# Patch-embedding vision transformer with ternary feed-forward and top-two expert mixture

A Trainium2 kernel in raw Bass, and a series of changes to it. Each change is traced through the code, then its result is given.

The kernel runs in phases: a patch embedding, a tower with two attention layers and a quantised feed-forward part, and a mixture of sixteen experts. Embedding and tower handle eight blocks of eight images in four trips, with two contexts whose PSUM banks are split four and four. In the expert phase the vector engine computes the routing, GPSIMD scatters each token's two copies into `xs_d`, and 26 trips of two 128-row tiles go through the selected expert's two matrices. The results are scattered into `weighted_d` and added to the base rows. Each engine has its own stream, and counted semaphores, whose waits inside the loops are scaled by the trip number, order the hand-overs between engines and DMAs.

## The inputs

The reference program's inputs, by name, type and shape:

~~~text
x: float32 [64, 3, 96, 96]
L0_tok_cls_token: float32 [1, 1, 256]
L0_tok_cls_pos_embedding: float32 [1, 1, 256]
L0_tok_ln1_g: float32 [768]
L0_tok_ln1_b: float32 [768]
L0_tok_W: float32 [768, 256]
L0_tok_bias: float32 [256]
L0_tok_ln2_g: float32 [256]
L0_tok_ln2_b: float32 [256]
L0_attn_wq: float32 [256, 256]
L0_attn_bq: float32 [256]
L0_attn_wk: float32 [256, 256]
L0_attn_bk: float32 [256]
L0_attn_wv: float32 [256, 256]
L0_attn_bv: float32 [256]
L0_attn_wp: float32 [256, 256]
L0_attn_bp: float32 [256]
L0_ffn_w1: float32 [1024, 256]
L0_ffn_conv_w: float32 [1024, 1, 3]
L0_ffn_conv_b: float32 [1024]
L0_ffn_w2: float32 [256, 1024]
L1_attn_Wq: float32 [256, 256]
L1_attn_bq: float32 [256]
L1_attn_Wk: float32 [256, 256]
L1_attn_bk: float32 [256]
L1_attn_Wv: float32 [256, 256]
L1_attn_bv: float32 [256]
L1_attn_Wo: float32 [256, 256]
L1_attn_bo: float32 [256]
L1_attn_rel_bias: float32 [257, 16]
L1_ffn_Wr: float32 [256, 16]
L1_ffn_br: float32 [16]
L1_ffn_W1: float32 [16, 256, 512]
L1_ffn_b1: float32 [16, 512]
L1_ffn_W2: float32 [16, 512, 256]
L1_ffn_b2: float32 [16, 256]
~~~

## The kernel

This version passes the check below. Parts that the changes do not touch are left out, as marked.

~~~python
from contextlib import ExitStack
import numpy as np
import concourse.bass as bass
from concourse import mybir
F32 = mybir.dt.float32
BF16 = mybir.dt.bfloat16
U32 = mybir.dt.uint32
I32 = mybir.dt.int32
ALU = mybir.AluOpType
ACT = mybir.ActivationFunctionType
AX = mybir.AxisListType
P = 128
B, C, IMG, PATCH = 64, 3, 96, 16
HP = IMG // PATCH
NP = HP * HP
T = NP + 1
D = 256
FP = C * PATCH * PATCH
KF = FP // P
H, DH = 16, 16
QH = 64 // DH
FH = 1024
MH = FH // P
E, EH = 16, 512
EPS = 1e-5
MAGIC = 1.5 * 2.0 ** 23
NI = 8
NB = B // NI
CTX = 2
ITERS = NB // CTX
NT = NI * T
J = 3
R = (NT + J - 1) // J
NTP = J * R
NPB = NI * NP
RP = NPB // J
NPAIR = NI // 2
HT = H * T
GH = 3
G = 6
GK = GH * T
PR = 64 + T
Y0 = 2 * PR
DV = DH + 1
COLS = NB * J
PAIRS = 2 * B * T
TILES = (PAIRS + E * (P - 1)) // P
SLOTS = TILES * P
NROWS = SLOTS + P
XW = D + 2
class Bag:
    pass
def phase(nc, fn, *args):
    with ExitStack() as c:
        used = []
        def sem(name):
            used.append(c.enter_context(nc.semaphore(name)))
            return used[-1]
# ... lines 59 to 62 left out
            def _(g):
                start = 0
                for i in range(1, len(numbers) + 1):
                    if i == len(numbers) or numbers[i] != numbers[i - 1] + 1:
                        g.sem_clear(range(numbers[start], numbers[i - 1] + 1))
                        start = i
def group_col(g):
    return GK * g if g < G - 1 else HT - GK
def build(nc, d, out):
    h0 = nc.dram_tensor("tokens_d", (B * T + P, D), F32, kind="Internal").ap()
    base_d = nc.dram_tensor("base_d", (COLS, R, D), F32, kind="Internal").ap()
    xs_d = nc.dram_tensor("xs_d", (NROWS, XW), F32, kind="Internal").ap()
    weighted_d = nc.dram_tensor("weighted_d", (2 * COLS * R + 2 * P, D), F32, kind="Internal").ap()
    b1_d = nc.dram_tensor("b1_d", (3, E * EH), BF16, kind="Internal").ap()
    b2_d = nc.dram_tensor("b2_d", (3, E * D), BF16, kind="Internal").ap()
    with ExitStack() as ctx:
        def sb(name, shape, dt=F32):
            return ctx.enter_context(nc.sbuf_tensor(name, shape, dt))
# ... lines 81 to 86 left out
        k.ps = ctx.enter_context(nc.psum_tensor("ps", [P, 8, 512], F32))
        with ExitStack() as tower_ctx:
            def sbt(name, shape, dt=F32):
                return tower_ctx.enter_context(nc.sbuf_tensor(name, shape, dt))
# ... lines 91 to 113 left out
def setup_embed(nc, ctx, sem, d, k, h0, xs_d, weighted_d, b1_d, b2_d):
    def sb(name, shape, dt=F32):
        return ctx.enter_context(nc.sbuf_tensor(name, shape, dt))
# ... lines 117 to 227 left out
    TCOLS = 2 * FH // ITERS
    def ternary(v, it):
        part = bass.ds(it * TCOLS, TCOLS)
        w_done = (k.w1[:, :, :].rearrange("p k n -> p (k n)"), k.w2[:, :, :].rearrange("p k n -> p (k n)"))
        for n in range(2):
            v.tensor_scalar(wq[n][:, part], wt[n][:, part], wscale[:, n:n + 1], MAGIC, ALU.mult, ALU.add)\
                .then_inc(wq_step, 1)
        v.wait_ge(wq_step, it * 6 + 5)
        for n in range(2):
            v.tensor_scalar(wq[n][:, part], wq[n][:, part], MAGIC, -1.0, ALU.subtract, ALU.max).then_inc(wq_step, 1)
        v.wait_ge(wq_step, it * 6 + 7)
        for n in range(2):
            v.tensor_scalar(w_done[n][:, part], wq[n][:, part], 1.0, None, ALU.min).then_inc(wq_step, 1)
    def start_tensor(t):
        t.wait_ge(ones_set, 3)
        t.wait_ge(gained, KF)
        for i in range(KF):
            mm = t.matmul(k.ps[:, 0, 0:D], mean_w[:, :], wc[:, i, 0:D], start=(i == 0), stop=(i == KF - 1))
# ... lines 246 to 267 left out
    NORM = 9
    PIECES = 10
# ... lines 270 to 275 left out
    with nc.Block() as block:
        @block.sync
        def _(sp):
            def load(c, it):
                sp.dma_start(c.x[:, :, :], d.x[:, bass.ds(it * (CTX * NPB) + c.s * NPB, NPB)]
                             .rearrange("(k p) n -> p k n", p=P)).then_inc(c.x_loaded, 16)
            start_loads(sp)
            for c in cs:
                load(c, 0)
            for dst, src in mid_loads:
                sp.dma_start(dst, src).then_inc(mid_loaded, 16)
            fill_dram(sp)
            def body(it, last, between=lambda: None):
                for c in cs:
                    if not last:
                        sp.wait_ge(c.prod_mm, it + 1)
                        load(c, it + 1)
                between()
                for c in cs:
                    sp.wait_ge(c.tok_done, it + 1)
                    for j in range(J):
                        for row, n, img, s in pieces(j):
                            sp.dma_start(h0[bass.ds(it * (CTX * NI * T) + ((c.s * NI + img) * T + 1 + s), n), :],
                                         c.tok[row:row + n, j, :]).then_inc(c.stored, 16)
            body(0, False, lambda: store_small(sp))
            with sp.Fori(1, ITERS - 1) as it:
                body(it, False)
            body(ITERS - 1, True)
            for c in cs:
                sp.wait_ge(c.stored, 16 * PIECES * ITERS)
            sp.wait_ge(filled, 16 * 3)
            sp.wait_ge(split_out, 16 * 6)
        @block.scalar
        def _(a):
            def square(c, it):
                a.wait_ge(c.x_loaded, it * 16 + 16)
                for i in range(KF):
                    a.activation(c.xx[:, i, :], c.x[:, i, :], ACT.Square).then_inc(c.squared, 1)
            square(cs[0], 0)
            for dst, src in late_loads:
                a.dma_start(dst, src).then_inc(late_loaded, 16)
            square(cs[1], 0)
            with a.Fori(1, ITERS) as it:
                for c in cs:
                    square(c, it)
            a.wait_ge(late_loaded, 16 * len(late_loads))
            for l in range(2):
                a.mul(k.attn[l].qb[:, :], k.attn[l].qb[:, :], DH ** -0.5).then_inc(q_scaled, 1)
        @block.tensor
        def _(t):
            def products(c, it, first):
                t.wait_ge(c.x_loaded, it * 16 + 16)
                if not first:
                    t.wait_ge(c.z_done, it)
                for j in range(J):
                    for i in range(KF):
                        t.matmul(ps[0:RP, 4 * c.s + j, 0:D + 1], c.x[:, i, RP * j:RP * j + RP], wc[:, i, :],
                                 start=(i == 0), stop=(i == KF - 1))
            def sum_squares(c, it):
                t.wait_ge(c.paired, it + 1)
                for j in range(J):
                    for i in range(KF // 2):
                        mm = t.matmul(ps[0:RP, 4 * c.s + 3, j:j + 1], c.xx[:, i, RP * j:RP * j + RP],
                                      k.ones[:, 0:1], start=(i == 0), stop=(i == KF // 2 - 1))
                mm.then_inc(c.prod_mm, 1)
            start_tensor(t)
            t.wait_ge(centred, 1)
            t.wait_ge(gained, KF + 1)
            products(cs[0], 0, True)
            sum_squares(cs[0], 0)
            products(cs[1], 0, True)
            t.wait_ge(centred, 2)
            t.wait_ge(wsum_done, 2)
            t.matmul(k.ps[:, 7, 0:2], k.ones[:, :], wsum[:, :], start=True, stop=True).then_inc(wsum_mm, 1)
            t.wait_ge(wq_step, 1)
            sum_squares(cs[1], 0)
            with t.Fori(1, ITERS) as it:
                for c in cs:
                    products(c, it, False)
                    sum_squares(c, it)
        @block.gpsimd
        def _(g):
            def pair(c, it, first):
                g.wait_ge(c.squared, it * KF + KF)
                g.tensor_tensor(c.xx[:, 0:KF // 2, :], c.xx[:, 0:KF // 2, :], c.xx[:, KF // 2:KF, :], ALU.add)\
                    .then_inc(c.paired, 1)
            def power(c, it, n):
                g.wait_ge(c.norm, it * NORM + (4, 7)[n])
                g.tensor_tensor(c.rstd[:, :], c.var[:, :], k.half[0:RP, :], ALU.pow).then_inc(c.powers, 1)
            def block_steps(c, it, first, then):
                power(c, it, 0)
                power(c, it, 1)
                then()
                g.wait_ge(c.norm, it * NORM + 9)
                if not first:
                    g.wait_ge(c.stored, it * (16 * PIECES))
                g.tensor_tensor(c.tok[:, :, :], c.z[:, :, :], pos[:, :, :], ALU.add).then_inc(c.tok_done, 1)
            a, b = cs
            start_gpsimd(g)
            pair(a, 0, True)
            g.wait_ge(pos_done, 1)
            block_steps(a, 0, True, lambda: pair(b, 0, True))
            block_steps(b, 0, True, lambda: pair(a, 1, False))
            reverse_rel(g)
            with g.Fori(1, ITERS - 1) as it:
                block_steps(a, it, False, lambda: pair(b, it, False))
                block_steps(b, it, False, lambda: pair(a, it + 1, False))
            last = ITERS - 1
            block_steps(a, last, False, lambda: pair(b, last, False))
            block_steps(b, last, False, lambda: None)
        @block.vector
        def _(v):
            def variance(c, it):
                sums = ps[0:RP, 4 * c.s:4 * c.s + J, D:D + 1].rearrange("p j o -> p (j o)")
                squares = ps[0:RP, 4 * c.s + 3, 0:J]
                v.wait_ge(c.prod_mm, it + 1)
                v.tensor_scalar(c.mean[:, :], sums, 1.0 / FP, None, ALU.mult).then_inc(c.norm, 1)
                v.wait_ge(c.norm, it * NORM + 1)
                v.scalar_tensor_tensor(c.mean[:, :], c.mean[:, :], -1.0, c.mean[:, :], ALU.mult, ALU.mult)\
                    .then_inc(c.norm, 1)
                v.wait_ge(c.norm, it * NORM + 2)
                v.scalar_tensor_tensor(c.var[:, :], squares, 1.0 / FP, c.mean[:, :], ALU.mult, ALU.add)\
                    .then_inc(c.norm, 1)
                v.wait_ge(c.norm, it * NORM + 3)
                v.tensor_scalar(c.var[:, :], c.var[:, :], EPS, None, ALU.add).then_inc(c.norm, 1)
            def project(c, it, first):
                v.wait_ge(c.powers, it * 2 + 1)
                if not first:
                    v.wait_ge(c.tok_done, it)
                for j in range(J):
                    zj = v.scalar_tensor_tensor(c.z[:, j, :], ps[0:RP, 4 * c.s + j, 0:D], c.rstd[:, j:j + 1],
                                                out_bias[:, :], ALU.mult, ALU.add)
                zj.then_inc(c.z_done, 1)
                v.wait_ge(c.z_done, it + 1)
                for j in range(J):
                    st = v.bn_stats(c.st[:, j, :], c.z[:, j, :])
                st.then_inc(c.norm, 1)
                v.wait_ge(c.norm, it * NORM + 5)
                v.nop(nofuse=True)
                for j in range(J):
                    mv = v.bn_aggr(c.mv[:, j, :], c.st[:, j, :])
                mv.then_inc(c.norm, 1)
                v.wait_ge(c.norm, it * NORM + 6)
                v.tensor_scalar(c.var[:, :], c.mv[:, :, 1:2].rearrange("p j o -> p (j o)"), EPS, None, ALU.add)\
                    .then_inc(c.norm, 1)
            def normalise(c, it):
                v.wait_ge(c.powers, it * 2 + 2)
                for j in range(J):
                    zj = v.tensor_scalar(c.z[:, j, :], c.z[:, j, :], c.mv[:, j, 0:1], c.rstd[:, j:j + 1],
                                         ALU.subtract, ALU.mult)
                zj.then_inc(c.norm, 1)
                v.wait_ge(c.norm, it * NORM + 8)
                v.tensor_tensor(c.z[:, :, :], c.z[:, :, :], g2[:, :].unsqueeze(1).broadcast_to([RP, J, D]), ALU.mult)\
                    .then_inc(c.norm, 1)
            start_vector(v)
            for c in cs:
                variance(c, 0)
                project(c, 0, True)
                if c.s == 0:
                    prepare_ternary(v)
                normalise(c, 0)
            small_vector(v)
            ternary(v, 0)
            with v.Fori(1, ITERS) as it:
                for c in cs:
                    variance(c, it)
                    project(c, it, False)
                    normalise(c, it)
                ternary(v, it)
def tower(nc, ctx, sem, k, h0, base_d, xs_d):
    def sb(name, shape, dt=F32):
        return ctx.enter_context(nc.sbuf_tensor("t_" + name, shape, dt))
    SIGNALS = dict(
# ... lines 449 to 454 left out
        yt_mm=8, yt=8, proj_mm=2, h_bias=2, h_attn=2,
        quant=7,
        xq_mm=1, xq=1, unit_mm=1, unit=1, hid_mm=8, hid=8, mid=8, left=8, right=8, silu=8, pad=1,
        hidt_mm=3, quant2=24,
        hq_mm=3, hq=3, out_mm=3, h_ffn=3,
        logit_mm=1, logit=1, xn_kept=1, base=1)
    filled = sem("filled_slots")
    cs = []
    for s in range(CTX):
        c = Bag()
        c.s, c.sem = s, {n: sem(f"{n}_{s}") for n in SIGNALS}
        c.ps = k.ps[:, 4 * s:4 * s + 4, :]
        c.h, c.hb, c.xh, c.qf = (sb(f"{n}{s}", [R, J, D]) for n in ("h", "hb", "xh", "qf"))
# ... lines 468 to 506 left out
    def wait(eng, c, it, name, n):
        eng.wait_ge(c.sem[name], it * SIGNALS[name] + n)
    images = "p (i t) -> p i t"
    img_bc = lambda table: table[:, :].unsqueeze(1).broadcast_to([P, NI, T])
    bft = lambda bank: bank.bitcast(BF16)
    LENGTH = dict(project0=30.0, attend0=38.0, ffn=50.0, project1=26.0, attend1=40.0)
    STAGES = tuple(LENGTH)
# ... lines 514 to 537 left out
    PAIR_SPAN = NPAIR + 2.5
    def sync_program(sp):
# ... lines 540 to 547 left out
        a, b = cs
        def body(it, first, last):
            for c in cs:
                if c is b and not first:
                    store(b, it - 1)
                if not last:
                    wait(sp, c, it, "h_bias", 1)
                    load(c, it + 1)
            store(a, it)
        load(a, 0)
        load(b, 0)
        for s in range(2):
            sp.dma_start(xs_d[0:SLOTS, :].rearrange("(a s p) n -> p s a n", s=2, p=P)[:, s, :, :],
                         k.filler[:, s:s + 1, :].broadcast_to([P, TILES // 2, XW])).then_inc(filled, 16)
        sp.dma_start(xs_d[SLOTS:NROWS, :], k.filler[:, 0, :]).then_inc(filled, 16)
        body(0, True, False)
        with sp.Fori(1, ITERS - 1) as it:
            body(it, False, False)
        body(ITERS - 1, False, True)
        store(b, ITERS - 1)
        sp.wait_ge(filled, 16 * 3)
        for c in cs:
            sp.wait_ge(c.sem["base_stored"], 16 * (ITERS + 1))
    def vector_program(v):
        for c in cs:
            v.memset(c.am2[:, :], 0.0).then_inc(c.sem["base_stored"], 16)
            v.memset(c.yt[:, :, NT:NTP], 0.0)
# ... lines 575 to 631 left out
        def bias_and_max(c, it, q):
# ... lines 633 to 638 left out
            v.tensor_tensor(by_bank(sc), c.ps[0:PR, 0:2, 0:HT // 2].rearrange("p r (f n) -> p r f n", f=2),
                            by_bank(k.attn[l].bias), ALU.add)\
                .then_inc(c.sem["biased"], 1)
            wait(v, c, it, "biased", q + 1)
            v.tensor_reduce(mx[0:PR, :], sc[0:PR, :].rearrange("p (h t) -> p h t", h=H), AX.X, ALU.max)\
                .then_inc(c.sem["row_max"], 1)
# ... lines 645 to 783 left out
    def gpsimd_program(g):
        def power(c, it, n):
            wait(g, c, it, "ln", 4 * n + 3)
            g.tensor_tensor(c.rstd[:, :], c.var[:, :], k.half[0:R, :], ALU.pow).then_inc(c.sem["ln_power"], 1)
        def add_bias(c, it, l):
            wait(g, c, it, "ln", 8 * l + 4)
# ... lines 790 to 831 left out
    def scalar_program(a):
        def evacuate_x(c, it, n):
            wait(a, c, it, "xt_mm", max(n, 1))
            a.activation(c.xt[:, :, :], c.ps[:, 0:2, 0:NTP], ACT.Copy).then_inc(c.sem["xt"], 1)
        def queries_keys(c, it, l):
            w = k.attn[l]
# ... lines 838 to 851 left out
        def exponent(c, it, q):
            wait(a, c, it, "shifted", q + 1)
            a.activation(c.sc2[0:PR, q % 2, :], c.sc2[0:PR, q % 2, :], ACT.Exp).then_inc(c.sem["prob"], 1)
        def evacuate_prob(c, it, q):
            wait(a, c, it, "probt_mm", q + 1)
            for b, (g, n) in enumerate(((0, 4), (4, 2))):
                src = c.ps[0:GK, 2 + b, 0:n * PR].rearrange("p (g t) -> p g t", g=n)
                pt = a.activation(c.pt[:, g:g + n, 0:PR], src, ACT.Copy)
            pt.then_inc(c.sem["probt"], 1)
        def evacuate_y(c, it, q):
            wait(a, c, it, "yt_mm", q + 1)
            p = q % NPAIR
            src = c.ps[:, 2, 0:2 * P].rearrange("p (f i t) -> p f i t", f=2, i=2)
            dst = c.yt[:, :, 2 * T * p:2 * T * (p + 1)].rearrange("p f (i t) -> p f i t", i=2)
            a.activation(dst, src[:, :, :, 0:T], ACT.Copy).then_inc(c.sem["yt"], 1)
        def ffn(c, it):
            yield 0.13
            wait(a, c, it, "xq_mm", 1)
            src = bft(c.ps[:, 0, :])[:, 0:2 * J * (R + 1)].rearrange("p (f j t) -> p f j t", f=2, j=J)
            a.activation(c.xq[:, :, :].rearrange("p f (j t) -> p f j t", j=J), src[:, :, :, 0:R], ACT.Copy)\
                .then_inc(c.sem["xq"], 1)
            wait(a, c, it, "unit_mm", 1)
            a.activation(c.unit, c.ps[:, 1, 0:NTP], ACT.Copy, scale=k.wunit[:, 0:1]).then_inc(c.sem["unit"], 1)
            for m in range(MH):
                yield 0.2 + 0.035 * m
# ... lines 877 to 883 left out
            for j in range(J):
                yield (0.67, 0.77, 0.91)[j]
                wait(a, c, it, "hq_mm", j + 1)
                src = bft(c.ps[:, 2 * (j % 2), :])[:, 0:MH * (R + 1)].rearrange("p (m t) -> p m t", m=MH)
                a.activation(c.hq[:, :, R * j:R * j + R], src[:, :, 0:R], ACT.Copy).then_inc(c.sem["hq"], 1)
        def stage(name, c, it):
            if name == "ffn":
# ... lines 891 to 913 left out
    def tensor_program(t):
        def transpose_x(c, it, n):
            wait(t, c, it, "ln", 4 * n + 4)
            for j in range(J):
                for f in range(2):
                    tr = t.transpose(c.ps[:, f, R * j:R * j + R], c.xh[:, j, P * f:P * f + P], k.ident[0:R, 0:R])
            tr.then_inc(c.sem["xt_mm"], 1)
        def project(c, which, l, f, bank):
            w = k.attn[l].w
# ... lines 923 to 943 left out
        def value_transposes(c, it, l):
            for q in range(4):
# ... lines 946 to 950 left out
                for i in range(2):
                    for f in range(2):
                        tr = t.transpose(c.ps[0:GK, (q + 2) % 4, D * i + P * f:D * i + P * f + P],
                                         c.vr[:, f, 2 * q + i, :, :].rearrange("p r t -> p (r t)"), k.ident[:, :])
                tr.then_inc(c.sem["vt_mm"], 1)
        def scores(c, it, q):
            l, p = divmod(q, NPAIR)
            if p == 0:
                wait(t, c, it, *(("rope_sum", 2) if l == 0 else ("q1", 2)))
                wait(t, c, it, "keys", 2 * l + 2)
                wait(t, c, it, "values", 4 * l + 4)
            else:
                wait(t, c, it, "biased", q)
            t.nop(nofuse=True)
            for f in range(2):
                for r in range(2):
                    for i in range(2):
                        rows = slice(64 * r, 64 * r + 64)
                        n = 2 * p + i
                        m = (64, T)[i]
                        mm = t.matmul(c.ps[64 * i:64 * i + m, r, QH * T * f:QH * T * (f + 1)],
                                      c.qt[rows, f, T * n:T * n + m],
                                      c.kd[rows, f, n, :, :].rearrange("p o t -> p (o t)"), start=True, stop=True,
                                      skip_group_check=True)
            mm.then_inc(c.sem["score_mm"], 1)
        def transpose_prob(c, it, q):
            wait(t, c, it, "prob", q + 1)
            if q % NPAIR:
                wait(t, c, it, "yt", q)
            for g in range(G):
                tr = t.transpose(c.ps[0:GK, 2 + g // 4, PR * (g % 4):PR * (g % 4 + 1)],
                                 c.sc2[0:PR, q % 2, group_col(g):group_col(g) + GK], k.ident[0:PR, 0:PR])
            tr.then_inc(c.sem["probt_mm"], 1)
        def weigh_values(c, it, q):
            wait(t, c, it, "probt", q + 1)
            t.nop(nofuse=True)
            for i in range(2):
# ... lines 988 to 991 left out
                    mm = t.matmul(c.ps[64 * i:64 * i + m, 3, Y0 + DV * h:Y0 + DV * (h + n)],
                                  c.pt[:, g, 64 * i:64 * i + m],
                                  c.v[:, 2 * (q % NPAIR) + i, h:h + n, :].rearrange("p h n -> p (h n)"),
                                  start=True, stop=True, skip_group_check=True)
            mm.then_inc(c.sem["pv_mm"], 1)
        def transpose_y(c, it, q):
            wait(t, c, it, "y", q + 1)
            for f in range(2):
                tr = t.transpose(c.ps[:, 2, P * f:P * f + PR], c.y[0:PR, P * f:P * f + P], k.ident[0:PR, 0:PR])
            tr.then_inc(c.sem["yt_mm"], 1)
        def output_projection(c, it, l):
            wait(t, c, it, "yt", NPAIR * (l + 1))
            dst = c.ps[0:R, 2:4, :].rearrange("p b n -> p (b n)")
            for j in range(J):
                for f in range(2):
# ... lines 1007 to 1009 left out
        def transpose_hidden(c, it, j):
# ... lines 1011 to 1018 left out
            for m in range(MH):
                tr = t.transpose(dst[:, P * m:P * m + P], c.a[:, m, R * j:R * j + R], k.ident[:, :])
            tr.then_inc(c.sem["hidt_mm"], 1)
        def ffn(c, it):
            yield 0.12
            wait(t, c, it, "quant", 7)
            dst = bft(c.ps[:, 0, :])
            for j in range(J):
                for f in range(2):
                    o = (R + 1) * (J * f + j)
                    tr = t.transpose(dst[:, o:o + R], c.qb[:, j, P * f:P * f + P], k.ident_bf[0:R, 0:R])
            tr.then_inc(c.sem["xq_mm"], 1)
            for j in range(J):
                mm = t.matmul(c.ps[:, 1, R * j:R * j + R], c.unit_in[:, j:j + 1].broadcast_to([R, P]),
# ... lines 1033 to 1051 left out
            for j in range(J):
# ... lines 1053 to 1055 left out
                for m in range(MH):
                    tr = t.transpose(dst[:, (R + 1) * m:(R + 1) * m + R], c.qb2[0:R, P * m:P * m + P],
                                     k.ident_bf[0:R, 0:R])
                tr.then_inc(c.sem["hq_mm"], 1)
                yield (0.69, 0.79, 0.93)[j]
                wait(t, c, it, "hq", j + 1)
# ... lines 1062 to 1114 left out
def experts(nc, ctx, sem, d, k, base_d, xs_d, weighted_d, b1_d, b2_d, out):
    def sb(name, shape, dt=F32):
        return ctx.enter_context(nc.sbuf_tensor(name, shape, dt))
    ew1 = sb("ew1", [P, E, 2, EH])
    ew2 = sb("ew2", [P, E, EH // P, D])
    eb1, eb2 = sb("eb1_rows", [3, E, EH], BF16), sb("eb2_rows", [3, E, D], BF16)
    ones_bf = sb("ones_bf", [P, P], BF16)
    tile_expert = sb("tile_expert", [1, TILES], I32)
    ew_loaded, eb_loaded = sem("ew_loaded"), sem("eb_loaded")
    ps = k.ps
    with ExitStack() as dctx:
        def sbd(name, shape, dt=F32):
            return dctx.enter_context(nc.sbuf_tensor(name, shape, dt))
        w1, w2 = sbd("weight1", [R, COLS]), sbd("weight2", [R, COLS])
        dest = [sbd("dest1", [R, COLS], U32), sbd("dest2", [R, COLS], U32)]
        row_ids = sbd("row_ids", [R, 2, COLS])
        scattered, tagged = [sem("scattered_first_half"), sem("scattered_second_half")], sem("rows_tagged")
        big = [R, COLS, E]
        pr, pr2, ta, tb = (sbd(n, big) for n in ("probs", "probs_rest", "tmp_a", "tmp_b"))
        oh = [sbd("choice1", big), sbd("choice2", big)]
        both = sbd("both", big, BF16)
        red, m1, m2, top = (sbd(n, [R, COLS]) for n in ("red", "m1", "m2", "top"))
        nt, na, nb_ = sbd("n_tiles", [R, E]), sbd("tiles_a", [R, E]), sbd("tiles_b", [R, E])
# ... lines 1138 to 1145 left out
        with nc.Block() as block:
            @block.sync
            def _(sp):
                for dst, src in tables:
                    sp.dma_start(dst, src).then_inc(t_loaded, 16)
                for n, (dst, src) in enumerate(((eb1, b1_d), (eb2, b2_d))):
                    sp.dma_start(dst[:, :, :].rearrange("i e n -> i (e n)"), src).then_inc(eb_loaded, 16)
                for e in range(E):
                    sp.dma_start(ew1[:, e, :, :], d.W1[e].rearrange("(k p) n -> p k n", p=P)).then_inc(ew_loaded, 16)
                for e in range(E):
                    sp.dma_start(ew2[:, e, :, :], d.W2[e].rearrange("(k p) n -> p k n", p=P)).then_inc(ew_loaded, 16)
            @block.scalar
            def _(a):
                a.wait_ge(step, 2)
                a.activation(pr[:, :, :], pr[:, :, :], ACT.Exp).then_inc(expo, 1)
            @block.tensor
            def _(t):
                t.wait_ge(t_loaded, 16 * len(tables))
                t.wait_ge(counted, 1)
                flat = both[:, :, :].rearrange("p c e -> p (c e)")
                t.matmul(ps[0:R, 0, 0:COLS * E], upto_bf[:, :], flat, start=True, stop=True).then_inc(counted, 1)
                t.matmul(ps[0:R, 1, 0:COLS * E], ones_bf[0:R, 0:R], flat, start=True, stop=True).then_inc(counted, 1)
            @block.vector
            def _(v):
                count = [0]
                def beside(instruction):
                    instruction.then_inc(step, 1)
                    count[0] += 1
                def did(instruction):
                    beside(instruction)
                    v.wait_ge(step, count[0])
                def over_e(table):
                    return table[:, :].unsqueeze(2).broadcast_to(big)
                def over_c(table):
                    return table[:, :].unsqueeze(1).broadcast_to(big)
                did(v.tensor_reduce(m1[:, :], k.logits[:, :, :], AX.X, ALU.max))
                did(v.tensor_tensor(pr[:, :, :], k.logits[:, :, :], over_e(m1), ALU.subtract))
                v.wait_ge(t_loaded, 16 * len(tables))
                beside(v.memset(ones_bf[:, :], 1.0))
                beside(v.tensor_copy(upto_bf[:, :], upto[:, :]))
# ... lines 1186 to 1193 left out
                    did(v.tensor_reduce(top[:, :], ta[:, :, :], AX.X, ALU.max))
                    did(v.tensor_tensor(oh[n][:, :, :], ta[:, :, :], over_e(top), ALU.is_ge))
                    if n == 0:
                        did(v.scalar_tensor_tensor(pr2[:, :, :].rearrange("p c e -> p (c e)"),
                                                   oh[0][:, :, :].rearrange("p c e -> p (c e)"), -2.0,
                                                   pr[:, :, :].rearrange("p c e -> p (c e)"), ALU.mult, ALU.add))
                beside(v.tensor_tensor(oh[0][:, :, :], oh[0][:, :, :], over_e(valid), ALU.mult))
                did(v.tensor_tensor(oh[1][:, :, :], oh[1][:, :, :], over_e(valid), ALU.mult))
                v.tensor_add(both[:, :, :], oh[0][:, :, :], oh[1][:, :, :]).then_inc(counted, 1)
                did(v.tensor_add(red[:, :], m1[:, :], m2[:, :]))
                did(v.tensor_scalar(red[:, :], red[:, :], 1e-9, None, ALU.max))
                did(v.reciprocal(red[:, :], red[:, :]))
                beside(v.tensor_mul(w1[:, :], m1[:, :], red[:, :]))
                did(v.tensor_mul(w2[:, :], m2[:, :], red[:, :]))
                v.wait_ge(counted, 3)
                did(v.tensor_copy(ta[:, :, :].rearrange("p c e -> p (c e)"), ps[0:R, 1, 0:COLS * E]))
                src, dst = ta, tb
                s = 1
                while s < COLS:
                    beside(v.tensor_copy(dst[:, 0:s, :], src[:, 0:s, :]))
                    did(v.tensor_add(dst[:, s:, :], src[:, s:, :], src[:, 0:COLS - s, :]))
                    src, dst = dst, src
                    s *= 2
                did(v.tensor_scalar(nt[:, :], src[:, COLS - 1, :], 1.0 / P, (P - 1) / P - 0.5 + 0.5 / P,
                                    ALU.mult, ALU.add))
                did(v.tensor_scalar(nt[:, :], nt[:, :], MAGIC, None, ALU.add))
                did(v.tensor_scalar(nt[:, :], nt[:, :], MAGIC, None, ALU.subtract))
                did(v.tensor_copy(na[:, :], nt[:, :]))
                a_, b_ = na, nb_
                s = 1
                while s < E:
                    beside(v.tensor_copy(b_[:, 0:s], a_[:, 0:s]))
                    did(v.tensor_add(b_[:, s:], a_[:, s:], a_[:, 0:E - s]))
                    a_, b_ = b_, a_
                    s *= 2
                did(v.tensor_tensor(b_[:, :], a_[:, :], nt[:, :], ALU.subtract))
                beside(v.tensor_scalar(b_[:, :], b_[:, :], float(P), None, ALU.mult))
                did(v.tensor_tensor(dst[:, :, :].rearrange("p c e -> p (c e)"),
                                    src[:, :, :].rearrange("p c e -> p (c e)"), ps[0:R, 1, 0:COLS * E], ALU.subtract))
                did(v.tensor_tensor(src[:, :, :].rearrange("p c e -> p (c e)"),
                                    dst[:, :, :].rearrange("p c e -> p (c e)"), ps[0:R, 0, 0:COLS * E], ALU.add))
                did(v.tensor_tensor(src[:, :, :], src[:, :, :], over_c(b_), ALU.add))
                for n in range(2):
                    did(v.tensor_tensor(dst[:, :, :], src[:, :, :], oh[n][:, :, :], ALU.mult))
                    did(v.tensor_reduce(red[:, :], dst[:, :, :], AX.X, ALU.add))
                    v.tensor_tensor(dest[n][:, :], red[:, :], spare[:, n, :], ALU.add).then_inc(dests, 1)
                    v.wait_ge(dests, n + 1)
                did(v.tensor_tensor(tile_cmp[:, :, :], tile_no[:, :].unsqueeze(2).broadcast_to([1, TILES, E]),
                                    a_[0:1, :].unsqueeze(1).broadcast_to([1, TILES, E]), ALU.is_ge))
                did(v.tensor_reduce(tile_sum[:, :], tile_cmp[:, :, :], AX.X, ALU.add))
                v.tensor_scalar(tile_expert[:, :], tile_sum[:, :], float(E - 1), None, ALU.min)\
                    .then_inc(experts_known, 1)
            @block.gpsimd
            def _(g):
                g.wait_ge(t_loaded, 16 * len(tables))
                for n, w in enumerate((w1, w2)):
                    g.wait_ge(dests, n + 1)
                    for half in range(2):
                        part = slice(half * COLS // 2, (half + 1) * COLS // 2)
                        if n == 1:
                            g.wait_ge(scattered[half], 16 * COLS // 2)
                        g.tensor_copy(k.xn[:, part, D:D + 1], row_ids[:, n, part].unsqueeze(2)).then_inc(tagged, 1)
                        g.tensor_copy(k.xn[:, part, D + 1:XW], w[:, part].unsqueeze(2)).then_inc(tagged, 1)
                        g.wait_ge(tagged, 4 * n + 2 * half + 2)
                        for i in range(part.start, part.stop):
                            g.indirect_dma_start(xs_d, bass.IndirectOffsetOnAxis(ap=dest[n][:, i:i + 1], axis=0),
                                                 k.xn[:, i, :], None).then_inc(scattered[half], 16)
                for half in range(2):
                    g.wait_ge(scattered[half], 16 * COLS)
    cs = []
    for s in range(2):
        c = Bag()
        c.s = s
        c.x, c.xt = sb(f"mx{s}", [P, XW]), sb(f"mxt{s}", [P, 2, P])
        c.h, c.ht, c.o = sb(f"mh{s}", [P, EH]), sb(f"mht{s}", [P, EH]), sb(f"mo{s}", [P, D])
# ... lines 1269 to 1277 left out
    N = TILES // 2
    warm = sb("warm", [P, N])
    with nc.Block() as block:
        @block.sync
        def _(sp):
            def load(c, it):
                sp.dma_start(c.x[:, :], xs_d[bass.ds(it * (2 * P) + c.s * P, P), :]).then_inc(c.x_in, 16)
            for c in cs:
                load(c, 0)
            sp.dma_start(k.xn[:, :, 0:D], base_d.rearrange("c r n -> r c n")).then_inc(base_in, 16)
            with sp.Fori(1, N) as it:
                for c in cs:
                    sp.wait_ge(c.x_turned, it)
                    sp.nop(nofuse=True)
                    sp.wait_ge(c.tag_kept, it)
                    sp.nop(nofuse=True)
                    load(c, it)
            sp.wait_ge(base_in, 16)
        @block.gpsimd
        def _(g):
            def body(it, first):
                for c in cs:
                    g.wait_ge(c.tag_kept, it + 1)
                    if not first:
                        g.wait_ge(c.o_out, it * 16)
                    g.nop(nofuse=True)
                    g.tensor_copy(c.to[:, :], c.tag[:, 0:1]).then_inc(c.tags, 1)
                    g.tensor_copy(c.weight[:, :], c.tag[:, 1:2]).then_inc(c.tags, 1)
                for c in cs:
                    g.wait_ge(c.tags, it * 2 + 2)
                    g.wait_ge(c.o_ready, it + 1)
                    g.nop(nofuse=True)
                    g.indirect_dma_start(weighted_d, bass.IndirectOffsetOnAxis(ap=c.to[:, 0:1], axis=0),
                                         c.o[:, :], None).then_inc(c.o_out, 16)
            body(0, True)
            with g.Fori(1, N) as it:
                body(it, False)
            for c in cs:
                g.wait_ge(c.o_out, 16 * N)
        @block.tensor
        def _(t):
            t.wait_ge(ew_loaded, 16 * 2 * E)
            t.wait_ge(eb_loaded, 32)
            def turn_x(c, it):
                t.wait_ge(c.x_in, it * 16 + 16)
                for f in range(2):
                    tr = t.transpose(c.ps[:, 0, P * f:P * f + P], c.x[:, P * f:P * f + P], k.ident[:, :])
                tr.then_inc(c.x_turned, 1)
            def body(it, first, last):
                experts_of = []
                for c in cs:
                    e = t.value_load(tile_expert[0:1, bass.ds(it * 2 + c.s, 1)], min_val=0, max_val=E - 1)
                    experts_of.append(e)
                    t.matmul(c.ps[:, 1, :], ones_bf[0:3, :], eb1[:, bass.ds(e, 1), :].rearrange("i o n -> i (o n)"),
                             start=True, stop=False)
                    t.wait_ge(c.xt_ready, it + 1)
                    for f in range(2):
                        mm = t.matmul(c.ps[:, 1, :], c.xt[:, f, :],
                                      ew1[:, bass.ds(e, 1), f, :].rearrange("p o n -> p (o n)"),
                                      start=False, stop=(f == 1))
                    mm.then_inc(c.h_mm, 1)
                for c in cs:
                    if not last:
                        turn_x(c, it + 1)
                    t.wait_ge(c.gelu, it + 1)
                    for f in range(4):
                        tr = t.transpose(c.ps[:, 2, P * f:P * f + P], c.h[:, P * f:P * f + P], k.ident[:, :])
                    tr.then_inc(c.h_turned, 1)
                for c, e in zip(cs, experts_of):
                    if not first:
                        t.wait_ge(c.o_ready, it)
                    t.matmul(c.ps[:, 3, 0:D], ones_bf[0:3, :], eb2[:, bass.ds(e, 1), :].rearrange("i o n -> i (o n)"),
                             start=True, stop=False)
                    t.wait_ge(c.ht_ready, it + 1)
                    for f in range(4):
                        mm = t.matmul(c.ps[:, 3, 0:D], c.ht[:, P * f:P * f + P],
                                      ew2[:, bass.ds(e, 1), f, :].rearrange("p o n -> p (o n)"),
                                      start=False, stop=(f == 3))
                    mm.then_inc(c.o_mm, 1)
            for c in cs:
                turn_x(c, 0)
            body(0, True, False)
            with t.Fori(1, N - 1) as it:
                body(it, False, False)
            body(N - 1, False, True)
        @block.scalar
        def _(a):
            with a.Fori(0, N) as it:
                a.activation(warm[:, bass.ds(it, 1)], k.ones[:, 0:1], ACT.Gelu)
                for c in cs:
                    a.wait_ge(c.h_mm, it + 1)
                    a.activation(c.h[:, :], c.ps[:, 1, :], ACT.Gelu).then_inc(c.gelu, 1)
        @block.vector
        def _(v):
            def turned_x(c, it, first):
                v.wait_ge(c.x_turned, it + 1)
                if not first:
                    v.wait_ge(c.h_mm, it)
                v.tensor_copy(c.xt[:, :, :].rearrange("p f n -> p (f n)"), c.ps[:, 0, 0:2 * P]).then_inc(c.xt_ready, 1)
                if not first:
                    v.wait_ge(c.tags, it * 2)
                v.tensor_copy(c.tag[:, :], c.x[:, D:XW]).then_inc(c.tag_kept, 1)
            def body(it, first, last):
                for c in cs:
                    v.wait_ge(c.h_turned, it + 1)
                    v.tensor_copy(c.ht[:, :], c.ps[:, 2, :]).then_inc(c.ht_ready, 1)
                    if not last:
                        turned_x(c, it + 1, False)
                for c in cs:
                    v.wait_ge(c.tags, it * 2 + 2)
                    if not first:
                        v.wait_ge(c.o_out, it * 16)
                    v.wait_ge(c.o_mm, it + 1)
                    v.tensor_scalar(c.o[:, :], c.ps[:, 3, 0:D], c.weight[:, :], None, ALU.mult).then_inc(c.o_ready, 1)
            for c in cs:
                turned_x(c, 0, True)
            body(0, True, False)
            with v.Fori(1, N - 1) as it:
                body(it, False, False)
            body(N - 1, False, True)
# ... lines 1398 to 1403 left out
    with nc.Block() as block:
# ... lines 1405 to 1409 left out
        def _(sp):
            for b in range(NB):
                load(sp, b, 0)
            sp.wait_ge(stored, 16 * 2 * NB)
        @block.vector
        def _(v):
            for b in range(NB):
                sums = k.xn[:, J * b:J * b + J, 0:D]
                v.wait_ge(got_in[b], 32)
                for n in range(2):
                    v.tensor_tensor(sums, got[b][n].rearrange("p (j n) -> p j n", j=J), sums, ALU.add)\
                        .then_inc(added, 1)
                    if n == 0:
                        v.wait_ge(added, 2 * b + 1)
        @block.scalar
        def _(a):
            for b in range(NB):
                load(a, b, 1)
            for b in range(NB):
                a.wait_ge(added, 2 * b + 2)
                start = NT * b
                a.dma_start(out_rows[start:start + (J - 1) * R, :].rearrange("(j p) n -> p j n", p=R),
                            k.xn[:, J * b:J * b + J - 1, 0:D]).then_inc(stored, 16)
                start += (J - 1) * R
                a.dma_start(out_rows[start:start + last_rows, :], k.xn[0:last_rows, J * b + J - 1, 0:D])\
                    .then_inc(stored, 16)
# ... lines 1436 to 1480 left out
def kernel(**inputs):
# ... lines 1482 to 1486 left out
    def give(name, array):
# ... lines 1488 to 1490 left out
        return nc.dram_tensor(name, array.shape, mybir.dt.from_np(array.dtype), kind="ExternalInput").ap()
# ... lines 1492 to 1514 left out
    out = nc.dram_tensor("out", (B, T, D), F32, kind="ExternalOutput").ap()
# ... lines 1516 to 1519 left out
~~~

## The check

Each version is built for the chip and then run in the instruction-level simulator with its race detector on. The run must end, and the outputs must be finite and agree with the reference within bounds. A version can fail by a data race (a PSUM bank conflict among them), a semaphore race, a deadlock, NaN or inf, wrong values, a read of memory that it has not written, or a refusal by the build. The simulator fills memory that was never written with NaN and refuses most reads of bytes that still belong to an earlier tile.

## Change 1, to the kernel above

~~~diff
--- before.py
+++ after.py
@@ -1120,7 +1120,8 @@
     eb1, eb2 = sb("eb1_rows", [3, E, EH], BF16), sb("eb2_rows", [3, E, D], BF16)
     ones_bf = sb("ones_bf", [P, P], BF16)
     tile_expert = sb("tile_expert", [1, TILES], I32)
-    ew_loaded, eb_loaded = sem("ew_loaded"), sem("eb_loaded")
+    ew1_loaded, eb_loaded = sem("ew1_loaded"), sem("eb_loaded")
+    ew2_loaded = [sem("ew2_loaded_even"), sem("ew2_loaded_odd")]
     ps = k.ps
     with ExitStack() as dctx:
         def sbd(name, shape, dt=F32):
@@ -1151,9 +1152,12 @@
                 for n, (dst, src) in enumerate(((eb1, b1_d), (eb2, b2_d))):
                     sp.dma_start(dst[:, :, :].rearrange("i e n -> i (e n)"), src).then_inc(eb_loaded, 16)
                 for e in range(E):
-                    sp.dma_start(ew1[:, e, :, :], d.W1[e].rearrange("(k p) n -> p k n", p=P)).then_inc(ew_loaded, 16)
+                    sp.dma_start(ew1[:, e, :, :], d.W1[e].rearrange("(k p) n -> p k n", p=P)).then_inc(ew1_loaded, 16)
                 for e in range(E):
-                    sp.dma_start(ew2[:, e, :, :], d.W2[e].rearrange("(k p) n -> p k n", p=P)).then_inc(ew_loaded, 16)
+                    if e >= 2:
+                        sp.wait_ge(ew2_loaded[e % 2], 16 * (e // 2))
+                    sp.dma_start(ew2[:, e, :, :], d.W2[e].rearrange("(k p) n -> p k n", p=P))\
+                        .then_inc(ew2_loaded[e % 2], 16)
             @block.scalar
             def _(a):
                 a.wait_ge(step, 2)
@@ -1316,7 +1320,9 @@
                 g.wait_ge(c.o_out, 16 * N)
         @block.tensor
         def _(t):
-            t.wait_ge(ew_loaded, 16 * 2 * E)
+            t.wait_ge(ew1_loaded, 16 * E)
+            for even_odd in ew2_loaded:
+                t.wait_ge(even_odd, 16 * E // 2)
             t.wait_ge(eb_loaded, 32)
             def turn_x(c, it):
                 t.wait_ge(c.x_in, it * 16 + 16)
~~~

The change replaces `ew_loaded` with `ew1_loaded` and an even and odd pair `ew2_loaded`, and makes the sync engine wait before all but the first two `ew2` loads. Two things are to be checked: whether each wait on `ew2_loaded[e % 2]` names a count that the loads already issued on it reach, and whether the tensor engine's waits together cover every load of `ew1` and `ew2`.

With `E = 16`, the second loop puts eight `ew2` loads on each member of `ew2_loaded`, 16 per load. Before load `e` the sync engine waits for `16 * (e // 2)` on `ew2_loaded[e % 2]`. At `e = 2` that is 16, and only load 0 has been issued on the even semaphore. At `e = 15` it is 112, and loads 1, 3 and so on to 13 are seven on the odd one.

Each wait therefore names everything issued on its semaphore so far. It cannot pass on a mixture of two loads' partial increments, the hazard that the Trainium skill's page "DMA: Bandwidth & Descriptors" describes. The loads waited for are already issued and need no other engine.

The `ew1` loop adds 16 × 16 = 256 to `ew1_loaded`, and the tensor engine waits for `16 * E`, which is 256. Each of the pair ends at 8 × 16 = 128, and `16 * E // 2` is 128. These are full totals, so all 32 loads have landed before a matmul reads `ew1` or `ew2`.

Verdict: it passes the check.

Result: the version passed the check.

## Change 2, on top of change 1

~~~diff
--- before.py
+++ after.py
@@ -41,6 +41,7 @@
 GK = GH * T
 PR = 64 + T
 Y0 = 2 * PR
+YT0 = HT // 2
 DV = DH + 1
 COLS = NB * J
 PAIRS = 2 * B * T
@@ -307,17 +308,16 @@
             sp.wait_ge(split_out, 16 * 6)
         @block.scalar
         def _(a):
-            def square(c, it):
-                a.wait_ge(c.x_loaded, it * 16 + 16)
-                for i in range(KF):
-                    a.activation(c.xx[:, i, :], c.x[:, i, :], ACT.Square).then_inc(c.squared, 1)
-            square(cs[0], 0)
+            a.wait_ge(front_loaded, 16 * len(front_loads))
+            for dst, src in mid_loads:
+                a.dma_start(dst, src).then_inc(mid_loaded, 16)
             for dst, src in late_loads:
                 a.dma_start(dst, src).then_inc(late_loaded, 16)
-            square(cs[1], 0)
-            with a.Fori(1, ITERS) as it:
+            with a.Fori(0, ITERS) as it:
                 for c in cs:
-                    square(c, it)
+                    a.wait_ge(c.x_loaded, it * 16 + 16)
+                    for i in range(KF):
+                        a.activation(c.xx[:, i, :], c.x[:, i, :], ACT.Square).then_inc(c.squared, 1)
             a.wait_ge(late_loaded, 16 * len(late_loads))
             for l in range(2):
                 a.mul(k.attn[l].qb[:, :], k.attn[l].qb[:, :], DH ** -0.5).then_inc(q_scaled, 1)
@@ -331,7 +331,6 @@
                     for i in range(KF):
                         t.matmul(ps[0:RP, 4 * c.s + j, 0:D + 1], c.x[:, i, RP * j:RP * j + RP], wc[:, i, :],
                                  start=(i == 0), stop=(i == KF - 1))
-            def sum_squares(c, it):
                 t.wait_ge(c.paired, it + 1)
                 for j in range(J):
                     for i in range(KF // 2):
@@ -342,17 +341,14 @@
             t.wait_ge(centred, 1)
             t.wait_ge(gained, KF + 1)
             products(cs[0], 0, True)
-            sum_squares(cs[0], 0)
+            t.wait_ge(wsum_done, 2)
+            t.matmul(k.ps[:, 6, 0:2], k.ones[:, :], wsum[:, :], start=True, stop=True).then_inc(wsum_mm, 1)
+            t.wait_ge(wq_step, 1)
+            t.wait_ge(centred, 2)
             products(cs[1], 0, True)
-            t.wait_ge(centred, 2)
-            t.wait_ge(wsum_done, 2)
-            t.matmul(k.ps[:, 7, 0:2], k.ones[:, :], wsum[:, :], start=True, stop=True).then_inc(wsum_mm, 1)
-            t.wait_ge(wq_step, 1)
-            sum_squares(cs[1], 0)
             with t.Fori(1, ITERS) as it:
                 for c in cs:
                     products(c, it, False)
-                    sum_squares(c, it)
         @block.gpsimd
         def _(g):
             def pair(c, it, first):
@@ -861,9 +857,10 @@
         def evacuate_y(c, it, q):
             wait(a, c, it, "yt_mm", q + 1)
             p = q % NPAIR
-            src = c.ps[:, 2, 0:2 * P].rearrange("p (f i t) -> p f i t", f=2, i=2)
+            src = c.ps[:, 1, YT0:YT0 + 2 * PR].rearrange("p (f t) -> p f t", f=2)
             dst = c.yt[:, :, 2 * T * p:2 * T * (p + 1)].rearrange("p f (i t) -> p f i t", i=2)
-            a.activation(dst, src[:, :, :, 0:T], ACT.Copy).then_inc(c.sem["yt"], 1)
+            both = bass.AP(src.tensor, src.offset, [list(src.ap[0]), list(src.ap[1]), [64, 2], [1, T]])
+            a.activation(dst, both, ACT.Copy).then_inc(c.sem["yt"], 1)
         def ffn(c, it):
             yield 0.13
             wait(a, c, it, "xq_mm", 1)
@@ -961,6 +958,9 @@
                 wait(t, c, it, "values", 4 * l + 4)
             else:
                 wait(t, c, it, "biased", q)
+            if p > 2:
+                t.nop(nofuse=True)
+                wait(t, c, it, "yt", q - 2)
             t.nop(nofuse=True)
             for f in range(2):
                 for r in range(2):
@@ -976,8 +976,10 @@
         def transpose_prob(c, it, q):
             wait(t, c, it, "prob", q + 1)
             if q % NPAIR:
-                wait(t, c, it, "yt", q)
+                wait(t, c, it, "probt", q)
             for g in range(G):
+                if g == 4 and q % NPAIR:
+                    wait(t, c, it, "y", q)
                 tr = t.transpose(c.ps[0:GK, 2 + g // 4, PR * (g % 4):PR * (g % 4 + 1)],
                                  c.sc2[0:PR, q % 2, group_col(g):group_col(g) + GK], k.ident[0:PR, 0:PR])
             tr.then_inc(c.sem["probt_mm"], 1)
@@ -995,9 +997,10 @@
                                   start=True, stop=True, skip_group_check=True)
             mm.then_inc(c.sem["pv_mm"], 1)
         def transpose_y(c, it, q):
+            wait(t, c, it, "biased", NPAIR * (q // NPAIR) + min(q % NPAIR + 3, NPAIR))
             wait(t, c, it, "y", q + 1)
             for f in range(2):
-                tr = t.transpose(c.ps[:, 2, P * f:P * f + PR], c.y[0:PR, P * f:P * f + P], k.ident[0:PR, 0:PR])
+                tr = t.transpose(c.ps[:, 1, YT0 + PR * f:YT0 + PR * (f + 1)], c.y[0:PR, P * f:P * f + P], k.ident[0:PR, 0:PR])
             tr.then_inc(c.sem["yt_mm"], 1)
         def output_projection(c, it, l):
             wait(t, c, it, "yt", NPAIR * (l + 1))
~~~

The change reorders the embedding's loads and products, issues `mid_loads` from the scalar queue, sends the `wsum` product to bank 6, and moves the transposed `y` to bank 1 under new waits. Two things are to be checked: whether each `mid_loads` destination is written by one DMA that `mid_loaded` counts once, and whether the reader of the `wsum` product reads the bank that the matmul writes.

The sync stream still holds `for dst, src in mid_loads:` with `sp.dma_start(dst, src).then_inc(mid_loaded, 16)`, just before `fill_dram(sp)`. The scalar stream now runs the same loop over the same list, after only `a.wait_ge(front_loaded, 16 * len(front_loads))`. Each destination gets two writes, one from the SP queue and one from the ACT queue, and the second waits for nothing on `mid_loaded`.

The Trainium skill's page "DMA: Bandwidth & Descriptors" gives a waited completion semaphore as the ordering that a kernel author has between DMAs. These writes have none, which is a data race. Their bytes agree, but `mid_loaded` rises by 32 per entry, so a wait for 16 per entry would no longer prove that every destination landed.

The `wsum` matmul now writes `k.ps[:, 6, 0:2]`. Its reader worked with bank 7 in the version it starts from, and no hunk alters that reader, so it reads the wrong bank. This second fault comes later: the matmul follows `products(cs[0], 0, True)`, which needs squares that the scalar engine issues after its `mid_loads`.

Verdict: it fails with a data race.

Result: the version failed with a data race.

~~~text
RaceCondition: Single-core race (core 0)
WRITE(w1_raw) without proper synchronization with prior op WRITE(w1_raw) that updates mid_loaded to 16, but this WRITE only waited on mid_loaded >= 0. Both are SDMA packets (numbered per (queue, engine) ring, over the whole run, in the order their producers registered them): prior is packets on HWDGE queue of SP (qSPDynamicHW) engines 0,1,2,3,4,5,6,7,8,9,10,11,12,13,14,15 (#6 on engine 0); current is packets on HWDGE queue of Activation (qActDynamicHW) engines 0,1,2,3,4,5,6,7,8,9,10,11,12,13,14,15 (#0 on engine 0): different DMA queues, and nothing but a waited semaphore orders packets across  [cut]
[cut]
~~~

## Change 3, to the kernel above

~~~diff
--- before.py
+++ after.py
@@ -1226,8 +1226,13 @@
                     did(v.tensor_add(b_[:, s:], a_[:, s:], a_[:, 0:E - s]))
                     a_, b_ = b_, a_
                     s *= 2
+                did(v.tensor_tensor(tile_cmp[:, :, :], tile_no[:, :].unsqueeze(2).broadcast_to([1, TILES, E]),
+                                    a_[0:1, :].unsqueeze(1).broadcast_to([1, TILES, E]), ALU.is_ge))
+                did(v.tensor_reduce(tile_sum[:, :], tile_cmp[:, :, :], AX.X, ALU.add))
+                v.tensor_scalar(tile_expert[:, :], tile_sum[:, :], float(E - 1), None, ALU.min)\
+                    .then_inc(experts_known, 1)
                 did(v.tensor_tensor(b_[:, :], a_[:, :], nt[:, :], ALU.subtract))
-                beside(v.tensor_scalar(b_[:, :], b_[:, :], float(P), None, ALU.mult))
+                did(v.tensor_scalar(b_[:, :], b_[:, :], float(P), None, ALU.mult))
                 did(v.tensor_tensor(dst[:, :, :].rearrange("p c e -> p (c e)"),
                                     src[:, :, :].rearrange("p c e -> p (c e)"), ps[0:R, 1, 0:COLS * E], ALU.subtract))
                 did(v.tensor_tensor(src[:, :, :].rearrange("p c e -> p (c e)"),
@@ -1238,28 +1243,20 @@
                     did(v.tensor_reduce(red[:, :], dst[:, :, :], AX.X, ALU.add))
                     v.tensor_tensor(dest[n][:, :], red[:, :], spare[:, n, :], ALU.add).then_inc(dests, 1)
                     v.wait_ge(dests, n + 1)
-                did(v.tensor_tensor(tile_cmp[:, :, :], tile_no[:, :].unsqueeze(2).broadcast_to([1, TILES, E]),
-                                    a_[0:1, :].unsqueeze(1).broadcast_to([1, TILES, E]), ALU.is_ge))
-                did(v.tensor_reduce(tile_sum[:, :], tile_cmp[:, :, :], AX.X, ALU.add))
-                v.tensor_scalar(tile_expert[:, :], tile_sum[:, :], float(E - 1), None, ALU.min)\
-                    .then_inc(experts_known, 1)
             @block.gpsimd
             def _(g):
                 g.wait_ge(t_loaded, 16 * len(tables))
                 for n, w in enumerate((w1, w2)):
                     g.wait_ge(dests, n + 1)
-                    for half in range(2):
-                        part = slice(half * COLS // 2, (half + 1) * COLS // 2)
-                        if n == 1:
-                            g.wait_ge(scattered[half], 16 * COLS // 2)
-                        g.tensor_copy(k.xn[:, part, D:D + 1], row_ids[:, n, part].unsqueeze(2)).then_inc(tagged, 1)
-                        g.tensor_copy(k.xn[:, part, D + 1:XW], w[:, part].unsqueeze(2)).then_inc(tagged, 1)
-                        g.wait_ge(tagged, 4 * n + 2 * half + 2)
-                        for i in range(part.start, part.stop):
-                            g.indirect_dma_start(xs_d, bass.IndirectOffsetOnAxis(ap=dest[n][:, i:i + 1], axis=0),
-                                                 k.xn[:, i, :], None).then_inc(scattered[half], 16)
-                for half in range(2):
-                    g.wait_ge(scattered[half], 16 * COLS)
+                    if n == 1:
+                        g.wait_ge(scattered[0], 16 * COLS)
+                    g.tensor_copy(k.xn[:, :, D:D + 1], row_ids[:, n, :].unsqueeze(2)).then_inc(tagged, 1)
+                    g.tensor_copy(k.xn[:, :, D + 1:XW], w[:, :].unsqueeze(2)).then_inc(tagged, 1)
+                    g.wait_ge(tagged, 2 * n + 2)
+                    for i in range(COLS):
+                        g.indirect_dma_start(xs_d, bass.IndirectOffsetOnAxis(ap=dest[n][:, i:i + 1], axis=0),
+                                             k.xn[:, i, :], None).then_inc(scattered[n], 16)
+                g.wait_ge(scattered[1], 16 * COLS)
     cs = []
     for s in range(2):
         c = Bag()
@@ -1379,10 +1376,10 @@
                 v.tensor_copy(c.tag[:, :], c.x[:, D:XW]).then_inc(c.tag_kept, 1)
             def body(it, first, last):
                 for c in cs:
+                    if not last:
+                        turned_x(c, it + 1, False)
                     v.wait_ge(c.h_turned, it + 1)
                     v.tensor_copy(c.ht[:, :], c.ps[:, 2, :]).then_inc(c.ht_ready, 1)
-                    if not last:
-                        turned_x(c, it + 1, False)
                 for c in cs:
                     v.wait_ge(c.tags, it * 2 + 2)
                     if not first:
~~~

The change computes `tile_expert` earlier, scatters each choice whole with one `scattered` semaphore per choice, and runs `turned_x` for the next iteration before the copy into `c.ht`. Two things are to be checked: whether all first-choice scatters have read `k.xn` before its tag columns are rewritten, and whether the waits in `turned_x` can all be met before the vector engine reaches `c.h_turned`.

`COLS` is `NB * J`, which is 24, so for `n = 0` the loop issues 24 scatters of 16 each on `scattered[0]`, 384 in all. For `n = 1` GPSIMD first waits at `g.wait_ge(scattered[0], 16 * COLS)`, also 384, and only then writes columns `D` and `D + 1` of `k.xn`. The full count means every first-choice scatter has finished with its rows. `tagged` rises by two per choice against `2 * n + 2`, and `scattered[1]` ends at 384 against 384.

In trip `it`, `turned_x(c, it + 1, False)` needs `x_turned` at `it + 2`, `h_mm` at `it + 1` and `tags` at `2 * it + 2`. The tensor engine issues both contexts' `h_mm` matmuls first, and each `turn_x(c, it + 1)` before that context's `h` transposes; between them it waits on `gelu`, which the scalar engine supplies. The load for that `turn_x` needs `x_turned` and `tag_kept` at `it + 1`, set earlier. `tags` needs `tag_kept` at `it + 1` and `o_out` at `16 * it`, which rest on the vector engine's previous trip. None depends on this trip's `c.ht` copy, so no circle closes.

Verdict: it passes the check.

Result: the version passed the check.
